# A change to a kernel

A Trainium2 kernel in raw Bass. Each change is traced through the code before it is run; then its result is given, and at the end why.

## The inputs

From the reference program:

~~~python
kernel_name = 'mk_flamingo_gated_d2_seqx_r4_67ae4e'
~~~

The reference program's inputs, by name, type and shape:

~~~text
x: float32 [16, 128, 256]
ctx_1024: float32 [16, 128, 256]
mask_BxS_ik0: int32 [16, 128]
g_xattn: float32 [2]
g_ffn: float32 [2]
L0_xattn_Wq: float32 [256, 256]
L0_xattn_bq: float32 [256]
L0_xattn_Wk: float32 [256, 256]
L0_xattn_bk: float32 [256]
L0_xattn_Wv: float32 [256, 256]
L0_xattn_bv: float32 [256]
L0_xattn_Wo: float32 [256, 256]
L0_xattn_bo: float32 [256]
L0_ffn_Wg: float32 [16, 256]
L0_ffn_W1: float32 [16, 256, 256]
L0_ffn_W2: float32 [16, 128, 256]
L0_ffn_Ws1: float32 [256, 512]
L0_ffn_Ws2: float32 [256, 256]
L1_xattn_Wq: float32 [256, 256]
L1_xattn_bq: float32 [256]
L1_xattn_Wk: float32 [256, 256]
L1_xattn_bk: float32 [256]
L1_xattn_Wv: float32 [256, 256]
L1_xattn_bv: float32 [256]
L1_xattn_Wo: float32 [256, 256]
L1_xattn_bo: float32 [256]
L1_ffn_router_w: float32 [256, 8]
L1_ffn_router_b: float32 [8]
L1_ffn_W1: float32 [8, 256, 1024]
L1_ffn_b1: float32 [8, 1024]
L1_ffn_W2: float32 [8, 1024, 256]
L1_ffn_b2: float32 [8, 256]
~~~

## The kernel

This version passes the check below. Parts that the changes do not touch are left out, as marked.

~~~python
from contextlib import ExitStack
import concourse.bass as bass
from concourse import mybir
F32 = mybir.dt.float32
BF16 = mybir.dt.bfloat16
I32 = mybir.dt.int32
U16 = mybir.dt.uint16
ALU = mybir.AluOpType
ACT = mybir.ActivationFunctionType
AX = mybir.AxisListType
P = 128
T = 16
D = 256
KT = D // P
# ... lines 15 to 20 left out
STAIR = 96 + P
# ... lines 22 to 27 left out
RUN_TILES = (47, 39)
# ... lines 29 to 36 left out
class Tile:
    def __init__(self, r, off, unroll=2):
        self.r, self.off, self.unroll = r, off, unroll
    def plus(self, k):
        return Tile(self.r, self.off + k, self.unroll)
    @property
    def v(self):
        return self.unroll * self.r + self.off
    @property
    def par(self):
        return self.off % 2
    @property
    def half(self):
        return self.unroll // 2 * self.r + self.off // 2
    @property
    def quarter(self):
        assert self.unroll == 4
        return self.r + self.off // 4
# ... lines 55 to 58 left out
def need(eng, sem, v):
    if isinstance(v, int) and v <= 0:
        return
    eng.wait_ge(sem, v)
# ... lines 63 to 68 left out
class Experts:
    def __init__(self, nc, eng, name, L):
        self.nc, self.eng, self.most = nc, eng, EXPERTS[L] - 1
        self.loaded = [eng.alloc_register(f"{name}{L}_{i}") for i in range(4)]
# ... lines 73 to 76 left out
    def fetch(self, table, j):
        self.eng.reg_load(self.loaded, table[0:1, bass.ds(j.v, 4)])
# ... lines 79 to 82 left out
    def last(self, scale, back=1):
        return self.bounded(self.eng.snap(self.kept[back - 1]), scale)
class Gate:
    def __init__(self, eng, passed):
        self.eng, self.passed, self.count, self.trips = eng, passed, 0, 1
    def __call__(self, *waits):
        for sem, v in waits:
            need(self.eng, sem, v)
        if not all(isinstance(v, int) for _, v in waits):
# ... lines 92 to 94 left out
        if self.count:
            self.eng.wait_ge(self.passed, self.count)
# ... lines 97 to 123 stand in the diff
def tiles(eng, n, first, last, step, gate=None, unroll=2):
    trips = (n - first - last) // unroll
    assert first + unroll * trips + last == n
    for i in range(first):
        step(Tile(0, i, unroll))
    if gate:
        gate.trips = trips
# ... lines 131 to 135 left out
        gate.trips = 1
    for i in range(n - last, n):
        step(Tile(0, i, unroll))
def build(nc, A, out):
    with ExitStack() as ctx:
        def sb(name, shape, dt=F32):
            return ctx.enter_context(nc.sbuf_tensor(name, shape, dt))
        def sem(name):
            return ctx.enter_context(nc.semaphore(name))
        def sem2(name):
            return [sem(f"{name}{i}") for i in range(2)]
# ... lines 147 to 155 left out
        gates = sb("gates", [P, 4])
# ... lines 157 to 166 left out
        slot = sb("slot", [P, 2, T], I32)
        best = sb("best", [P, 2, T])
        slot_pair = sb("slot_pair", [P, 2, 4], I32)
        taken = sb("taken", [P, 16])
        tail = sb("tail", [P, 16], I32)
        blank = sb("blank", [P, 2 * D + 2 * TAG], BF16)
        zeros = blank[:, 0:2 * D]
        choice = sb("choice", [P, 16 * 19 + 10])
# ... lines 175 to 181 stand in the diff
        ident = cf[:, 0:128]
        parity = cf[:, 128:130]
# ... lines 184 to 193 left out
        def part(cols):
            v = work[:, used[0]:used[0] + cols]
            used[0] += cols
            return v
        xn = [part(D) for _ in range(4)]
        xnT = [part(KT * P) for _ in range(4)]
        stage = part(SLAB[1])
        shared_cols = used[0]
# ... lines 202 to 209 stand in the diff
        mT, mrow = (part(P // 2).bitcast(BF16) for _ in range(2))
        ygot = [part(D) for _ in range(2)]
        xr = part(D)
        xs_tagged = [part(D + TAG) for _ in range(2)]
        xs = [v.bitcast(BF16) for v in xs_tagged]
# ... lines 215 to 264 left out
        qmask = arena[:, o:o + 2 * T * P].bitcast(I32)
        bias32 = arena[:, o + 2 * T * P:o + 2 * T * P + 8 * D].bitcast(F32)
        o = 7 * 2 * SLAB[1] + SLAB[1]
        qrow = arena[:, o:o + T * P].rearrange("p (t q) -> p t q", t=T)
# ... lines 269 to 283 left out
        const_in = sem("const_in")
        cf_in, cb_in, stairs_in, gate_in, mask_in = sem("cf_in"), sem("cb_in"), sem("stairs_in"), sem("gate_in"), sem("mask_in")
        wat_in = {n: sem("wat_in_" + n) for n in "qkvo"}
# ... lines 287 to 292 left out
        ones_ok = sem("ones_ok")
        st_ok, mv_ok, ve_ok, rstd_ok, xn_ok, pe_T, xnT_ok = (
            sem2(s) for s in ("st_ok", "mv_ok", "ve_ok", "rstd_ok", "xn_ok", "pe_T", "xnT_ok"))
        pe_k, pe_v, pe_q = sem("pe_k"), sem("pe_v"), sem("pe_q")
        k_ok, v_ok, q_ok = sem("k_ok"), sem("v_ok"), sem("q_ok")
        bias_ok, row_ok, qrow_ok = sem("bias_ok"), sem("row_ok"), sem("qrow_ok")
        pe_s, mx_ok, mh_ok, ml_ok, pe_mt, mt_ok = (sem(s) for s in ("pe_s", "mx_ok", "mh_ok", "ml_ok", "pe_mt", "mt_ok"))
        pe_e, exp_ok, pe_pv = sem("pe_e"), sem("exp_ok"), sem("pe_pv")
        ln_ok, rs_ok, o_ok, pe_o, x_ok = (sem(s) for s in ("ln_ok", "rs_ok", "o_ok", "pe_o", "x_ok"))
        hi_ok, lo_ok = sem2("hi_ok"), sem2("lo_ok")
        ahead_in, ahead_hi, ahead_lo = sem("ahead_in"), sem("ahead_hi"), sem("ahead_lo")
        pe_lg, lg_ok, kept_ok, xr_ok, xshi_ok, xs_ok = (
            sem(s) for s in ("pe_lg", "lg_ok", "kept_ok", "xr_ok", "xshi_ok", "xs_ok"))
        dve_link = sem("dve_link")
        picked, both_ok, pe_rank, rank_read, pair_ok = (
            sem(s) for s in ("picked", "both_ok", "pe_rank", "rank_read", "pair_ok"))
        expo_ok, m_ok, slot_ok, tail_ok = (sem(s) for s in ("expo_ok", "m_ok", "slot_ok", "tail_ok"))
        tail_out = sem2("tail_out")
        xthi_ok, xt_ok, index_ok = sem("xthi_ok"), sem("xt_ok"), sem("index_ok")
        scattered = sem2("scattered")
        sh_up, sh_sig, sh_h, sh_hi, sh_lo, sh_dn, sh_x = (
            sem("sh_" + s) for s in ("up", "sig", "h", "hi", "lo", "dn", "x"))
        sws_ok = sem("sws_ok")
# ... lines 316 to 322 stand in the diff
        added = [sem(f"added{i}") for i in range(4)]
        half_ok, cx_ok = sem("half_ok"), sem("cx_ok")
        now_ok = sem("now_ok")
        b2_in = sem("b2_in")
        stored = sem2("stored")
        gate_sem = {e: sem("gate_" + e) for e in ("act", "dve", "pe", "pool", "sp")}
        def fill_tails(eng, L, first, n, done):
            regs = [eng.alloc_register(f"tail{L}_{first}_{i}") for i in range(4)]
            for e in range(first, first + n, 4):
                eng.reg_load(regs, tail[0:1, e:e + 4])
                for r in regs:
                    after = nc.s_assert_within(eng.snap(r), 0, EXPERTS[L] * REGION - P,
                                               skip_runtime_bounds_check_because="a region has P rows more than tokens")
                    eng.dma_start(xg[L][bass.ds(after, P), :], blank[:].bitcast(I32) if L else zeros).then_inc(done, 16)
        block = ctx.enter_context(nc.Block())
        @block.sync
        def _(sp):
# ... lines 340 to 342 left out
            def load_x(t):
                sp.dma_start(at(x, t.v), A["x"][bass.ds(t.v, 1)].rearrange("a p d -> (a p) d")).then_inc(x_in[t.par], 16)
            def load_ctx(L, t):
                n = t.plus(T * L)
                need(sp, pe_v, n.v - 1)
                sp.dma_start(ctxT[t.par], A["ctxT"][bass.ds(t.v, 1)].rearrange("a p d -> (a p) d")).then_inc(ctx_in[t.par], 16)
            def load_stage(L, step):
                for tile, half, n in staged(L, step):
# ... lines 351 to 354 left out
                    sp.dma_start(stage[:, c], A[f"slab{L}"][tile][:, c]).then_inc(stage_in[half], 16)
            def load_ahead_stage(step):
                tile, half, k = AHEAD[step]
                need(sp, ahead_lo, k)
                sp.dma_start(stage[:, slab_half(1, 1)], A["slab1"][tile][:, slab_half(1, half)]).then_inc(ahead_in, 16)
            def load_wat(L, n):
                i = "qkvo".index(n)
                sp.dma_start(wat[:, i].rearrange("p k d -> p (k d)"), A[f"wat{L}"][i]).then_inc(wat_in[n], 16)
            def store(t):
                need(sp, x_ok, t.v + T + 1)
                sp.dma_start(out[bass.ds(t.v * P, P), :], at(x, t.v)).then_inc(stored[t.par], 16)
            def load_bias(L):
# ... lines 367 to 372 stand in the diff
            load_ctx(0, Tile(0, 0))
# ... lines 374 to 380 stand in the diff
            load_wat(0, "o")
            load_stage(0, 0)
            for d, s in small:
                sp.dma_start(d, s).then_inc(const_in, 16)
            for L in range(2):
# ... lines 386 to 393 stand in the diff
                        load_ctx(L, t.plus(2))
                        if L == 0:
                            need(sp, x_in[t.par], 16 * (t.half + 1))
                            load_x(t.plus(2))
                    if t.v:
                        load_stage(L, t.v)
                    if L == 0 and t.v in AHEAD:
                        load_ahead_stage(t.v)
                    if L == 0 and t.v == 3:
                        sp.dma_start(sstage, A["shared_w"]).then_inc(sw_in, 16)
                    some = SPARE[L] * P // T
                    if isinstance(t.v, int) and t.v == 0:
                        sp.wait_ge(zero_set, 1)
                    if L and isinstance(t.v, int) and t.v == 0:
                        sp.wait_ge(blank_ok, 1)
                    sp.dma_start(xg[L][bass.ds(some * t.v + EXPERTS[L] * REGION, some), :],
                                 blank[some * t.par:some * t.par + some, :].bitcast(I32) if L else zeros[0:some, :]).then_inc(zero_out, 16)
                    if L and inside(t, -3):
                        store(t.plus(-3))
# ... lines 413 to 434 left out
                def load_rows(J, L=L, s=s, row_of=row_of):
# ... lines 436 to 441 left out
                    for i in range(2):
                        sp.dma_start((rows_in if L else rows0)[J.par][:, i, :], xg[L][bass.ds(row_of(J, i), P), :]).then_inc(s[f"rows{J.par}"], 16)
                def load_ahead(J, L=L, load_rows=load_rows):
                    if not isinstance(J.v, int) or J.v + 2 < SLOT_TILES[L] // 2:
                        load_rows(J.plus(2))
# ... lines 447 to 452 stand in the diff
                if L:
                    sp.wait_ge(code_ok, 1)
                    sp.dma_start(b2, A["L1_ffn_b2"].rearrange("e d -> (e d)").partition_broadcast(P).rearrange("p (e d) -> p e d", e=8)).then_inc(b2_in, 16)
# ... lines 456 to 461 stand in the diff
            pool.memset(zeros[:], 0.0).then_inc(zero_set, 1)
# ... lines 463 to 466 left out
            def power(w, n):
                need(pool, ve_ok[w], n.v + 1)
                to = column_of(kept_rstd, n) if w else rstd[w][:]
                pool.tensor_tensor(to, vareps[w][:], mhalf[:], ALU.pow).then_inc(rstd_ok[w], 1)
            def split_lo(L, step):
                for tile, half, n in staged(L, step):
                    c = slab_half(L, half)
                    pool.wait_ge(hi_ok[half], n + 1)
                    if L and tile == 7:
                        pool.wait_ge(q_ok, T + T // 2 * (half + 1))
                    pool.tensor_tensor(wlo[L][:, tile, c], stage[:, c], whi[L][:, tile, c], ALU.subtract).then_inc(lo_ok[half], 1)
            def split_ahead(step):
                tile, half, k = AHEAD[step]
                c = slab_half(1, half)
                pool.wait_ge(ahead_hi, k + 1)
                pool.tensor_tensor(wlo[1][:, tile, c], stage[:, slab_half(1, 1)], whi[1][:, tile, c], ALU.subtract).then_inc(ahead_lo, 1)
            def split_shared(half):
                c = slice(half * NS // 2, (half + 1) * NS // 2)
# ... lines 485 to 498 stand in the diff
                pool.tensor_tensor(xs[t.par][:, D:2 * D], xr, xs[t.par][:, 0:D], ALU.subtract).then_inc(xs_ok, 1)
            def low_turned(t):
                need(pool, xnT_ok[1], t.v + 1)
                gate((xthi_ok, t.v + 1))
                pool.tensor_tensor(at(xT, t.v)[:, KT * P:], xnT[2 + t.par], at(xT, t.v)[:, 0:KT * P], ALU.subtract).then_inc(xt_ok, 1)
            def shared_low(t):
                pool.wait_ge(sh_hi, t.v + 1)
                pool.tensor_tensor(sh_hlo[t.par], sh_hid[t.par], sh_hhi[t.par], ALU.subtract).then_inc(sh_lo, 1)
            def scatter(L, t):
                n = t.plus(T * L)
                gate((xs_ok, n.v + 1), (pair_ok, n.half + 1))
                if L:
                    pool.wait_ge(tag_ok, t.v + 1)
                for c in range(2):
                    pool.indirect_dma_start(xg[L], bass.IndirectOffsetOnAxis(ap=slot_pair[:, c, t.v % 4:t.v % 4 + 1], axis=0),
                                            xs_tagged[t.par].bitcast(I32) if L else xs[t.par][:, 0:2 * D], None).then_inc(scattered[t.par], 16)
# ... lines 515 to 520 left out
            def add_rows(j):
                if j:
                    pool.wait_ge(added[(j - 1) % 4], 16 * ((j - 1) // 4 + 1))
                pool.wait_ge(scaled, j + 1)
                pool.indirect_dma_start(out, bass.IndirectOffsetOnAxis(ap=whom[:, j:j + 1], axis=0), yrow[j % 4 // 2][:, j % 2, :], None,
                                        compute_op=ALU.add).then_inc(added[j % 4], 16)
            for L in range(2):
                if L:
                    pool.wait_ge(cf_in, 16)
                    pool.tensor_copy(blank[:, 2 * D:2 * D + 2].bitcast(F32), ids[:, T:T + 1]).then_inc(blank_ok, 1)
                    for o in range(2):
# ... lines 532 to 545 stand in the diff
                    if inside(t, -1) and t.v < T:
                        if jobs or L == 0:
# ... lines 548 to 550 left out
                            split_ahead(t.v - 1)
# ... lines 552 to 572 stand in the diff
                            low_rows(L, k)
# ... lines 574 to 594 stand in the diff
            for o in stored:
# ... lines 596 to 603 stand in the diff
            gate = Gate(act, gate_sem["act"])
            def keys(L, t):
                n = t.plus(T * L)
                need(act, pe_k, n.v + 1)
                need(act, pe_e, 4 * n.v - 4)
                for a in range(2):
                    i = act.activation(kbd[t.par][:, :, a, :], bank[6][:, 0:D].rearrange("p (m t) -> p m t", m=KT), ACT.Copy,
                                       scale=parity[:, a:a + 1])
                i.then_inc(k_ok, 1)
# ... lines 613 to 619 stand in the diff
                               bank[6][:, D:2 * D].rearrange("p (n c w) -> p n c w", c=2, w=HD), ACT.Copy).then_inc(v_ok, 1)
            def queries(t):
                need(act, pe_q, t.v + 1)
                need(act, pe_e, 4 * t.v - 4)
                act.activation(qT[t.par], bank[6][:, 0:D], ACT.Copy, scale=1.0 / 4).then_inc(q_ok, 1)
            def xnT_copy(w, L, t):
# ... lines 626 to 634 left out
                act.activation(xnT[2 * w + t.par], bank[5][:, w * D:(w + 1) * D], ACT.Copy).then_inc(xnT_ok[w], 1)
            def high_rows(L, t):
                n = t.plus(T * L)
                gate((kept_ok, n.v + 1), (xs_ok, n.v), (scattered[t.par], 32 * n.half))
                act.activation(xr, at(x, t.v), ACT.Identity, scale=kept_rstd[:, bass.ds(t.v, 1)],
                               bias=kept_shift[:, bass.ds(t.v, 1)]).then_inc(xr_ok, 1)
                need(act, xr_ok, n.v + 1)
                act.activation(xs[t.par][:, 0:D], xr, ACT.Copy).then_inc(xshi_ok, 1)
                if L:
                    act.wait_ge(fade_ok, t.half + 1)
                    act.activation(xs_tagged[t.par][:, D:D + TAG], tags[:, t.v, :], ACT.Copy).then_inc(tag_ok, 1)
# ... lines 646 to 681 left out
            def split_hi(L, tile, half, n):
                c = slab_half(L, half)
                act.wait_ge(stage_in[half], 16 * (n + 1))
                if L and tile in (6, 7):
                    act.wait_ge(qrow_ok, 1)
                    act.wait_ge(bias_ok, 4)
# ... lines 688 to 692 left out
            act.wait_ge(gate_in, 16)
            act.activation(tgate[:], gates[:], ACT.Tanh).then_inc(set_ok, 1)
            act.wait_ge(cf_in, 16)
            for L in range(2):
                act.add_instruction(mybir.InstLoadActFuncSet(name=nc.get_next_instruction_name(), act_func_set_id=LN_EXP, ins=[], outs=[]))
                if L == 0:
# ... lines 699 to 704 stand in the diff
                def fade(k):
                    need(act, less_ok, k // 2 + 1)
                    act.activation(tags[:, k:k + 2, 2], less, ACT.Exp).then_inc(fade_ok, 1)
                def attend(t, L=L):
                    rows = rows_at(t)
                    if inside(t, 1):
                        xnT_copy(0, L, t.plus(1))
                    if inside(t, -3) and t.v < T + 1:
# ... lines 713 to 735 stand in the diff
                        queries(t.plus(1))
                    if inside(t, 0):
                        max_copy(L, t)
                        for k in rows:
                            high_rows(L, k)
                        exps(L, t)
                        for i, job in enumerate(staged(L, t.v)):
# ... lines 743 to 805 left out
        def _(dve):
            gate = Gate(dve, gate_sem["dve"])
# ... lines 808 to 812 left out
            def moments(w, L, t, *waits):
                n = t.plus(T * L)
                gate(*waits)
                dve.bn_stats(stats[w][:], at(x, t.v)).then_inc(st_ok[w], 1)
                gate((st_ok[w], n.v + 1))
                dve.bn_aggr(meanvar[w][:], stats[w][:]).then_inc(mv_ok[w], 1)
                need(dve, mv_ok[w], n.v + 1)
                dve.tensor_scalar(vareps[w][:], meanvar[w][:, 1:2], EPS, None, ALU.add).then_inc(ve_ok[w], 1)
# ... lines 821 to 850 left out
            def divide(L, t):
# ... lines 852 to 857 left out
                dve.scalar_tensor_tensor(out=oT, in0=oT, scalar=2.0, in1=rsum, op0=ALU.add, op1=ALU.mult).then_inc(o_ok, 1)
# ... lines 859 to 862 left out
            def bias_high(L, half):
                c = slice(2 * D * half, 2 * D * (half + 1))
                if half:
                    dve.wait_ge(set_ok, 1)
                    link(dve.tensor_scalar(bias32[:, 3 * D:4 * D], bias32[:, 3 * D:4 * D], tgate[:, L:L + 1], None, ALU.mult))
                else:
                    dve.wait_ge(bv_in, 16 * (L + 1))
                link(dve.tensor_copy(bias3[:, c], bias32[:, c]))
                dve.tensor_tensor(bias32[:, c], bias32[:, c], bias3[:, c], ALU.subtract).then_inc(dve_link, 1)
                links[0] += 1
            def bias_low(L, half):
                c = slice(2 * D * half, 2 * D * (half + 1))
                dve.wait_ge(dve_link, links[0])
                dve.tensor_copy(bias3[32:64, c], bias32[32:64, c])
                link(dve.tensor_copy(bias3[64:128, c], bias32[64:128, c]))
# ... lines 878 to 889 stand in the diff
                need(dve, pe_lg, n.v + 1)
# ... lines 891 to 896 left out
            def choose(L, t, part):
                n, E = t.plus(T * L), EXPERTS[L]
                pair, rest, tmp, ohs, prod, both, m, m3, r = chosen(L)
                oh, at4, rank = ohs[t.v // 2 % 2], t.v % 4, tmp
# ... lines 901 to 933 left out
            def shared_low(t):
                need(dve, sh_hi, t.v + 1)
                dve.tensor_tensor(sh_hlo[t.par], sh_hid[t.par], sh_hhi[t.par], ALU.subtract).then_inc(sh_lo, 1)
            def shared_x(t):
                need(dve, sh_dn, t.v + 1)
                need(dve, xr_ok, t.v + 1)
                dve.scalar_tensor_tensor(out=at(x, t.v), in0=bank[2 + t.par][:, 0:D], scalar=tgate[:, 2:3],
                                         in1=at(x, t.v), op0=ALU.mult, op1=ALU.add).then_inc(sh_x, 1)
# ... lines 942 to 950 left out
            for L in range(2):
                def loaded(t, L=L):
                    return (x_in[t.par], 16 * (t.half + 1)) if L == 0 else (cx_ok, t.v + 1)
                def pads(L=L):
                    for i in range(2):
                        dve.memset(vpad[i], 0.0).then_inc(ones_ok, 1)
                    dve.memset(mrow, 0.0).then_inc(ones_ok, 1)
                t0, t1 = Tile(0, 0), Tile(0, 1)
# ... lines 959 to 979 stand in the diff
                    pads()
# ... lines 981 to 983 left out
                    dve.tensor_copy(tags[:, :, 0], ids[:, 0:T])
# ... lines 985 to 990 stand in the diff
                dve.wait_ge(ones_ok, 3 * (L + 1))
                if L:
                    dve.wait_ge(qrow_ok, 1)
                    queries(t0)
                def attend(t, L=L, loaded=loaded):
                    def last(k, *parts):
                        for part in parts:
                            choose(L, Tile(0, k), part)
# ... lines 999 to 1018 left out
                    if step_is(t, T - 1, T):
                        moments(1, L, t.plus(-1), (x_ok, t.v + T * L))
                    if L == 0 and t.v == T:
# ... lines 1022 to 1041 stand in the diff
                            shared(pair_of(2))
                        logits(L, t.plus(-2))
                    elif t.v == T + 1:
                        last(12, 2, 3)
# ... lines 1046 to 1048 left out
                        last(14, 0, 1)
                    elif t.v == T + 2:
# ... lines 1051 to 1056 stand in the diff
                dve.tensor_copy(tail[:, 0:E], taken[:, 0:E]).then_inc(tail_ok, 1)
                small = [rsmall[:, i * T:(i + 1) * T] for i in range(16)]
                count, whole = small[8][:, 0:E], small[9].bitcast(I32)[:, 0:E]
                link(dve.tensor_tensor(count, taken[:, 0:E], region[:, 0:E], ALU.subtract))
# ... lines 1061 to 1065 left out
                step, a = 1, 0
                while step < E:
                    dve.tensor_copy(ends[1 - a][:, 0:step], ends[a][:, 0:step])
                    link(dve.tensor_tensor(ends[1 - a][:, step:E], ends[a][:, step:E], ends[a][:, 0:E - step], ALU.add))
                    step, a = 2 * step, 1 - a
# ... lines 1071 to 1073 left out
                link(dve.tensor_tensor(over, starts[:, 0:nj].unsqueeze(2).to_broadcast([P, nj, E]),
                                       ends[a].unsqueeze(1).to_broadcast([P, nj, E]), ALU.is_ge))
                link(dve.tensor_tensor(skip, over, count.unsqueeze(1).to_broadcast([P, nj, E]), ALU.mult))
                te_f, row_f = rtmp[0][:, 512:512 + nj], rtmp[0][:, 576:576 + nj]
                dve.tensor_reduce(te_f, over, AX.X, ALU.add)
                link(dve.tensor_reduce(row_f, skip, AX.X, ALU.add))
                dve.tensor_scalar(tile_expert[:, 0:nj], te_f, float(E - 1), None, ALU.min)
# ... lines 1081 to 1090 stand in the diff
                    dve.tensor_scalar(tile_code[:], te_f, -1.0, float(E), ALU.mult, ALU.add).then_inc(code_ok, 1)
                def weights_begin(L=L, E=E, small=small):
                    dve.tensor_tensor(small[1], best[:, 1, :], best[:, 0, :], ALU.subtract).then_inc(m_ok, 1)
                    if L == 0:
                        dve.tensor_tensor(rtmp[0][:, 0:T * E].rearrange("p (t e) -> p t e", t=T),
                                          logit.rearrange("p (t e) -> p t e", t=T),
                                          best[:, 0, :].unsqueeze(2).to_broadcast([P, T, E]), ALU.subtract).then_inc(m_ok, 1)
# ... lines 1098 to 1144 left out
                def weigh(j, s=s):
                    which, code, fade = (row_tags[j.off // 2 % 2][:, :, k] for k in range(3))
# ... lines 1147 to 1207 left out
        def _(pe):
            gate = Gate(pe, gate_sem["pe"])
            def turn_x(w, L, t):
                need(pe, xn_ok[w], t.plus(T * L).v + 1)
                for k in range(KT):
                    i = pe.transpose(bank[5][:, w * D + k * P:w * D + (k + 1) * P], xn[2 * w + t.par][:, k * P:(k + 1) * P], ident)
                i.then_inc(pe_T[w], 1)
# ... lines 1215 to 1221 stand in the diff
                        pe.matmul(to, wat[:, 1, k, m * P:(m + 1) * P], ctxT[t.par][:, k * P:(k + 1) * P], start=(k == 0), stop=False)
                    i = pe.matmul(to, bias3[:, D + m * P:D + (m + 1) * P], terms, start=False, stop=True)
                i.then_inc(pe_k, 1)
# ... lines 1225 to 1231 stand in the diff
                pe.matmul(to, terms, bias3[:, 2 * D:3 * D], start=False, stop=True).then_inc(pe_v, 1)
# ... lines 1233 to 1240 stand in the diff
                        pe.matmul(to, wat[:, 0, k, m * P:(m + 1) * P], xnT[t.par][:, k * P:(k + 1) * P], start=(k == 0), stop=False)
# ... lines 1242 to 1245 left out
            def hide(turned, last):
                for b in range(4):
                    for i in range(4):
                        first = turned * STAIR + 96 - 32 * b
# ... lines 1250 to 1308 left out
            def bank7_read(L, residuals, routed, ranked):
                need(pe, x_ok, T * L + residuals)
                need(pe, lg_ok, T * L + routed)
                need(pe, rank_read, T // 2 * L + ranked)
# ... lines 1313 to 1318 left out
            def rank(L, t):
                n, E = t.plus(T * L), EXPERTS[L]
                both = chosen(L)[5]
                need(pe, both_ok, n.half + 1)
                ranks, totals = bank[7][:, D + 32:D + 32 + 2 * E], bank[7][:, D + 96:D + 96 + E]
                pe.matmul(ranks, earlier, both, start=True, stop=False, skip_group_check=True)
                pe.matmul(ranks[:, E:2 * E], onesb, both[:, 0:E], start=False, stop=True, skip_group_check=True)
                pe.matmul(totals, onesb, both[:, 0:E], start=True, stop=False, skip_group_check=True)
                i = pe.matmul(totals, onesb, both[:, E:2 * E], start=False, stop=True, skip_group_check=True)
                i.then_inc(pe_rank, 1)
# ... lines 1329 to 1335 left out
            def idle(n):
                with pe.Fori(0, n):
                    for _ in range(2):
                        pe.matmul(bank[7][:], zeros[:, 0:P], zeros, start=True, stop=True)
# ... lines 1340 to 1368 left out
                    shared_down(t.plus(-2))
# ... lines 1370 to 1402 stand in the diff
                        proj_q(L, t.plus(1))
# ... lines 1404 to 1407 left out
                    if inside(t, 1):
                        proj_v(L, t.plus(1))
                    if L == 0 and v == T:
# ... lines 1411 to 1417 stand in the diff
                        need(pe, mt_ok, t.plus(T * L).v + 1)
                        turn_x(0, L, t.plus(2))
                    if inside(t, -2) and v >= T - 1:
                        need(pe, mt_ok, min(v + 1, T) + T * L)
                        if v >= T:
                            need(pe, xnT_ok[1], v - 2 + T * L)
                        turn_x(1, L, t.plus(-2))
                    if v == T - 1:
# ... lines 1426 to 1435 stand in the diff
                        need(pe, mt_ok, t.plus(T * L).v + 1)
                        turn_x(1, L, t.plus(-2))
                    if v == T:
# ... lines 1439 to 1441 left out
                        bank7_read(L, T, 14, 6)
# ... lines 1443 to 1586 left out
SMALL = 3
# ... lines 1588 to 1595 left out
    for L in range(2):
# ... lines 1597 to 1600 left out
    for L in range(2):
# ... lines 1602 to 1637 left out
~~~

## The check

Each version is built for the chip and then run in the instruction-level simulator with its race detector on. The run must end, and the outputs must be finite and agree with the reference within bounds. A version can fail by a data race, a semaphore race, a deadlock, NaN or inf, wrong values, a read of memory that it has not written, or a refusal by the build. The simulator fills memory that was never written with NaN and refuses most reads of bytes that still belong to an earlier tile.

## Change 1, to the kernel above

~~~diff
--- before.py
+++ after.py
@@ -97,27 +97,25 @@
 def slab_half(L, half):
     return slice(half * SLAB[L] // 2, (half + 1) * SLAB[L] // 2)
 AHEAD = {step: (10 + k // 2, k % 2, k) for k, step in enumerate((0, 1, 2, 3, 4, 8, 9, 10, 11, 12, 13, 14))}
-ALONE = {9: (9, 0, T + 8), 11: (9, 1, T + 8), 13: (7, 0, T + 9), 15: (7, 1, T + 9)}
+ALONE = {6: (6, 0, T + 6), 7: (6, 1, T + 6), 8: (8, 0, T + 7), 9: (8, 1, T + 7), 10: (9, 0, T + 8), 11: (9, 1, T + 8),
+         12: (7, 0, T + 9), 15: (7, 1, T + 9)}
 def staged(L, step):
     if L == 0:
         return [(step, half, step) for half in range(2)]
-    if step < 8:
-        return [(step + step // 7, half, T + step) for half in range(2)]
+    if step < 6:
+        return [(step, half, T + step) for half in range(2)]
     return [ALONE[step]] if step in ALONE else []
 def inside(t, k):
     return not isinstance(t.v, int) or 0 <= t.v + k < T
 def step_is(t, *steps):
     return isinstance(t.v, int) and t.v in steps
-LATE = 14
-ROWS_LAST = {16: (9, 10), 17: (11, 12), 18: (13, 14, 15)}
+ROWS_LAST = {16: (10, 11), 17: (12, 13), 18: (14, 15)}
 def rows_at(t):
     if t.v in ROWS_LAST:
         return [Tile(0, k) for k in ROWS_LAST[t.v]]
-    return [t.plus(-7)] if inside(t, -7) else []
+    return [t.plus(-6)] if inside(t, -6) else []
 def rows_sent(t):
-    if t.v in ROWS_LAST:
-        return ([Tile(0, 8)] if t.v == T else []) + rows_at(t)
-    return [t.plus(-8)] if inside(t, -8) else []
+    return [t.plus(-7)] if inside(t, -7) and t.v < T else []
 def pair_of(q):
     return [Tile(0, q), Tile(0, q + 1)]
 LEFT = [[Tile(0, q), Tile(0, q + 1)] for q in range(8, T, 2)]
@@ -175,7 +173,7 @@
         top = sb("top", [P, 2, 8])
         place = sb("place", [P, 2, 8], mybir.dt.uint32)
         gsel = sb("gsel", [P, 2, T])
-        slot_now = sb("slot_now", [P, 2], I32)
+        slot_now = sb("slot_now", [P, 2, 2], I32)
         tile_row = sb("tile_row", [P, 48], I32)
         tile_expert = sb("tile_expert", [P, 48], I32)
         tile_code = sb("tile_code", [P, SLOT_TILES[1]])
@@ -202,8 +200,8 @@
         kbd = [part(KT * 2 * P).rearrange("p (m a t) -> p m a t", m=KT, a=2) for _ in range(2)]
         probT = [part(GH * P) for _ in range(4)]
         qT = [part(KT * P) for _ in range(2)]
+        ctxT = [part(KT * P) for _ in range(2)]
         vpad = [part(H // 2 * VB) for _ in range(2)]
-        ctxT = [part(KT * P) for _ in range(2)]
         oT = part(KT * P)
         rsum = part(D)
         rowmax = bank[0][:, 0:H].rearrange("p (i c) -> p i c", i=4)
@@ -316,7 +314,7 @@
         ex = [{s: sem(f"ex{L}_{s}") for s in
                ("rows0", "rows1", "pe_rT", "rT", "up", "upb", "sig", "h", "ha", "hi", "lo", "dn", "y") + (() if L else ("out0", "out1"))}
               for L in range(2)]
-        got = sem("got")
+        got = sem2("got")
         blank_ok, code_ok, less_ok, fade_ok, tag_ok = (sem(s) for s in ("blank_ok", "code_ok", "less_ok", "fade_ok", "tag_ok"))
         tags_read, same_ok, inverse_ok, weight_ok, scaled = (
             sem(s) for s in ("tags_read", "same_ok", "inverse_ok", "weight_ok", "scaled"))
@@ -367,6 +365,7 @@
                 need(sp, bias_ok, 2 * L)
                 sp.dma_start(bias32, A[f"bias{L}"].partition_broadcast(P)).then_inc(bv_in, 16)
             load_x(Tile(0, 0))
+            sp.dma_start(gates[:], A["gates"].partition_broadcast(P)).then_inc(gate_in, 16)
             sp.dma_start(cf[:], A["cf"]).then_inc(cf_in, 16)
             load_bias(0)
             load_wat(0, "k")
@@ -374,7 +373,6 @@
             sp.dma_start(cb[:].bitcast(U16), A["cb"]).then_inc(cb_in, 16)
             sp.dma_start(stairs.bitcast(U16), A["stairs"]).then_inc(stairs_in, 16)
             load_wat(0, "q")
-            sp.dma_start(gates[:], A["gates"].partition_broadcast(P)).then_inc(gate_in, 16)
             load_x(Tile(0, 1))
             load_wat(0, "v")
             load_ctx(0, Tile(0, 1))
@@ -386,8 +384,7 @@
                 if L:
                     for o in range(2):
                         sp.wait_ge(ex[0][f"out{o}"], 16 * SLOT_TILES[0] // 4)
-                    load_ctx(1, Tile(0, 0))
-                    load_ctx(1, Tile(0, 1))
+                    sp.wait_ge(got[0], 32)
                     load_stage(1, 0)
                 def attend(t, L=L):
                     if not isinstance(t.v, int) or t.v + 2 < T:
@@ -447,6 +444,8 @@
                 load_rows(Tile(0, 0))
                 load_rows(Tile(0, 1))
                 if L == 0:
+                    load_ctx(1, Tile(0, 0))
+                    load_ctx(1, Tile(0, 1))
                     sp.wait_ge(sh_up, T)
                     load_bias(1)
                     sp.dma_start(qmask, A["qmask"].partition_broadcast(P)).then_inc(mask_in, 16)
@@ -456,6 +455,8 @@
                 tiles(sp, SLOT_TILES[L] // 2, 2, 2, load_ahead)
             for s in stored:
                 sp.wait_ge(s, 16 * T // 2)
+            for i, o in enumerate(added):
+                sp.wait_ge(o, 16 * len(range(i, RUN_TILES[1], 4)))
         @block.gpsimd
         def _(pool):
             gate = Gate(pool, gate_sem["pool"])
@@ -485,14 +486,14 @@
                 pool.wait_ge(sws_ok, 1)
                 pool.tensor_tensor(slo[:, c], sstage[:, c], shi[:, c], ALU.subtract).then_inc(sws_ok, 1)
             def fetch(t):
-                gate((got, 32 * t.v), (cx_ok, t.v - 1))
+                gate((got[t.par], 32 * t.half), (cx_ok, t.v - 1))
                 if t.v == 1:
                     pool.wait_ge(pe_s, 4 * T)
-                pool.tensor_copy(slot_now[:].unsqueeze(2), slot[:, :, bass.ds(t.v, 1)]).then_inc(now_ok, 1)
+                pool.tensor_copy(slot_now[:, t.par].unsqueeze(2), slot[:, :, bass.ds(t.v, 1)]).then_inc(now_ok, 1)
                 gate((now_ok, t.v + 1))
                 for c in range(2):
                     pool.indirect_dma_start(gathered[t.par][c], None, y,
-                                            bass.IndirectOffsetOnAxis(ap=slot_now[:, c:c + 1], axis=0)).then_inc(got, 16)
+                                            bass.IndirectOffsetOnAxis(ap=slot_now[:, t.par, c:c + 1], axis=0)).then_inc(got[t.par], 16)
             def low_rows(L, t):
                 n = t.plus(T * L)
                 gate((xshi_ok, n.v + 1))
@@ -532,14 +533,11 @@
                         pool.wait_ge(ex[0][f"out{o}"], 16 * SLOT_TILES[0] // 4)
                     pool.wait_ge(index_ok, 1)
                     fetch(Tile(0, 0))
-                    pool.wait_ge(bias_ok, 4)
-                    pool.wait_ge(qrow_ok, 1)
+                    fetch(Tile(0, 1))
                 power(0, Tile(0, T * L))
                 if L:
-                    fetch(Tile(0, 1))
+                    fetch(Tile(0, 2))
                 power(0, Tile(0, T * L + 1))
-                if L:
-                    fetch(Tile(0, 2))
                 def attend(t, L=L):
                     made, sent = rows_at(t), rows_sent(t)
                     jobs = staged(L, t.v - 1) if 1 <= t.v < T else []
@@ -552,21 +550,20 @@
                         if L == 0 and t.v in (6, 7):
                             split_shared(t.v - 6)
                         pool.wait_ge(pe_pv, T * L + t.v)
-                    if L and t.v < T:
+                    early = L and inside(t, 3) and not sent and len(jobs) != 1
+                    if L:
                         for k in sent:
                             scatter(L, k)
-                    if L and inside(t, 3) and len(jobs) != 1:
+                    if early:
                         fetch(t.plus(3))
                     if inside(t, 2):
                         power(0, t.plus(T * L + 2))
                     if inside(t, -2) and t.v < T:
                         power(1, t.plus(T * L - 2))
-                    if t.v == T:
-                        power(1, t.plus(T * L - 1))
-                    if L == 0 and t.v < T:
+                    if L == 0:
                         for k in sent:
                             scatter(L, k)
-                    if L and inside(t, 3) and len(jobs) == 1:
+                    if L and inside(t, 3) and not early:
                         fetch(t.plus(3))
                     if t.v < T:
                         for k in made:
@@ -574,21 +571,21 @@
                     if t.v == T - 1:
                         power(1, t.plus(T * L - 1))
                         split_lo(L, t.v)
-                    if t.v == T:
-                        scatter(L, sent[0])
-                        low_rows(L, made[0])
+                        scatter(L, made[0])
+                    if t.v >= T:
+                        for i, k in enumerate(made):
+                            if L == 0:
+                                low_rows(L, k)
+                            scatter(L, k)
+                            if t.v == T and i == 0:
+                                power(1, t.plus(T * L - 1))
+                            if L == 0 and t.v == T + 2:
+                                for q in LEFT[0] if i == 0 else LEFT[1] + LEFT[2] + LEFT[3]:
+                                    shared_low(q)
                     if L == 0:
                         for k in {T: (13, 14), T + 1: (15,)}.get(t.v, (t.v - 3,)):
                             if 0 <= k < T:
                                 low_turned(Tile(0, k))
-                    if t.v >= T:
-                        for i, k in enumerate(made):
-                            if (i or t.v > T) and not (L and k.v >= LATE):
-                                low_rows(L, k)
-                            scatter(L, k)
-                            if L == 0 and t.v == T + 2:
-                                for q in LEFT[i] + (LEFT[i + 1] if i == 2 else []):
-                                    shared_low(q)
                 tiles(pool, T + LAG, T + LAG, 0, attend, gate)
                 if L == 0:
                     tiles(pool, SLOT_TILES[0] // 2, 2, 2, store_y)
@@ -596,8 +593,6 @@
                 pool.wait_ge(o, 16 * T // 2)
             for j in range(RUN_TILES[1]):
                 add_rows(j)
-            for i, o in enumerate(added):
-                pool.wait_ge(o, 16 * len(range(i, RUN_TILES[1], 4)))
             gate.close()
         @block.scalar
         def _(act):
@@ -613,7 +608,7 @@
             def values(L, t):
                 n = t.plus(T * L)
                 need(act, pe_v, n.v + 1)
-                if inside(t, 1):
+                if inside(t, 1) and not (L and t.v == 0):
                     need(act, pe_k, n.v + 2)
                 need(act, pe_pv, n.v - 1)
                 act.activation(vpad[t.par].rearrange("p (n c w) -> p n c w", c=3, w=HD)[:, :, 0:3:2, :],
@@ -699,6 +694,9 @@
                     xnT_copy(0, L, Tile(0, 0))
                 keys(L, Tile(0, 0))
                 if L:
+                    act.wait_ge(ones_ok, 3 * (L + 1))
+                    values(L, Tile(0, 0))
+                    keys(L, Tile(0, 1))
                     xnT_copy(0, L, Tile(0, 0))
                 else:
                     queries(Tile(0, 0))
@@ -713,23 +711,23 @@
                         xnT_copy(1, L, t.plus(-3))
                     if t.v == T + 1:
                         xnT_copy(1, L, t.plus(-2))
-                    if inside(t, 1):
+                    if inside(t, 1) and not (L and t.v == 0):
                         keys(L, t.plus(1))
-                    if inside(t, 0):
+                    if inside(t, 0) and not (L and t.v == 0):
                         values(L, t)
                     if L == 0 and t.v == T:
                         shared(pair_of(0))
                     if t.v == T:
                         xnT_copy(1, L, t.plus(-2))
-                    if L and t.v >= 7 and (t.v % 2 or t.v >= T):
-                        fade({T: 10, T + 1: 12, T + 2: 14}.get(t.v, t.v - 7))
+                    if L and t.v >= 6 and (t.v % 2 == 0 or t.v >= T):
+                        fade({T: 10, T + 1: 12, T + 2: 14}.get(t.v, t.v - 6))
                     last = 0 if t.v < T else len(rows) if L else 1
                     for k in rows[:last]:
                         high_rows(L, k)
                     if L == 0 and t.v >= T:
                         shared(pair_of(2 * (t.v - T) + 2))
-                        for k in rows[1:2]:
-                            high_rows(L, k)
+                        if t.v < T + 2:
+                            high_rows(L, rows[1])
                     if inside(t, -1) and t.v < T:
                         inverse_sums(L, t.plus(-1))
                     if L == 0 and inside(t, 1):
@@ -878,12 +876,15 @@
                 link(dve.tensor_tensor(bias32[64:128, c], bias32[64:128, c], bias3[64:128, c], ALU.subtract))
                 dve.tensor_copy(bias3[64:128, c], bias32[64:128, c]).then_inc(bias_ok, 1)
             def combine(t):
-                need(dve, got, 32 * (t.v + 1))
+                need(dve, got[t.par], 32 * (t.half + 1))
                 for c, done in enumerate((half_ok, cx_ok)):
                     dve.scalar_tensor_tensor(out=at(x, t.v), in0=gathered[t.par][c], scalar=gsel[:, c, bass.ds(t.v, 1)],
                                              in1=at(x, t.v), op0=ALU.mult, op1=ALU.add).then_inc(done, 1)
                     if c == 0:
                         need(dve, half_ok, t.v + 1)
+            def rows_low(t):
+                dve.wait_ge(xshi_ok, T + t.v + 1)
+                dve.tensor_tensor(xs[t.par][:, D:2 * D], xr, xs[t.par][:, 0:D], ALU.subtract).then_inc(xs_ok, 1)
             def logits(L, t):
                 n, E = t.plus(T * L), EXPERTS[L]
                 pair = chosen(L)[0][:, t.par, :]
@@ -959,21 +960,19 @@
                 if L == 0:
                     pads()
                     moments(0, L, t0, loaded(t0))
-                    bias_high(L, 0)
                     normalise(0, L, t0)
-                    bias_low(L, 0)
-                    moments(0, L, t1, loaded(t1))
-                    bias_high(L, 1)
+                    for half in range(2):
+                        bias_high(L, half)
+                        bias_low(L, half)
+                        if half == 0:
+                            moments(0, L, t1, loaded(t1))
                     normalise(0, L, t1)
-                    bias_low(L, 1)
                     dve.wait_ge(cf_in, 16)
                     link(dve.tensor_copy(taken[:, 0:EXPERTS[L]], region[:, 0:EXPERTS[L]]))
                 else:
                     for half in range(2):
                         bias_high(L, half)
                         bias_low(L, half)
-                    dve.wait_ge(mask_in, 16)
-                    dve.tensor_scalar(qrow.rearrange("p t q -> p (t q)"), qmask, 0.0, 0.25, ALU.not_equal, ALU.mult).then_inc(qrow_ok, 1)
                     for o in range(2):
                         dve.wait_ge(ex[0][f"out{o}"], 16 * SLOT_TILES[0] // 4)
                     link(dve.tensor_copy(taken[:, 0:EXPERTS[L]], region[:, 0:EXPERTS[L]]))
@@ -985,6 +984,8 @@
                     combine(t0)
                     moments(0, L, t0, loaded(t0))
                     normalise(0, L, t0)
+                    dve.wait_ge(mask_in, 16)
+                    dve.tensor_scalar(qrow.rearrange("p t q -> p (t q)"), qmask, 0.0, 0.25, ALU.not_equal, ALU.mult).then_inc(qrow_ok, 1)
                     combine(t1)
                     moments(0, L, t1, loaded(t1))
                     normalise(0, L, t1)
@@ -1022,20 +1023,16 @@
                         shared(pair_of(0))
                     if t.v < T:
                         if t.v % 2 and t.v >= 5:
-                            last(t.v - 5, 0)
-                        if t.v % 2 == 0 and t.v >= 6:
-                            last(t.v - 6, 1)
+                            last(t.v - 5, 0, 1)
                     if step_is(t, T - 1, T):
                         normalise(1, L, t.plus(-1))
                     if t.v == T - 1:
                         divide(L, t)
                     if t.v <= T and inside(t, -3):
                         logits(L, t.plus(-3))
-                    if t.v < T and t.v % 2 and t.v >= 7:
-                        last(t.v - 7, 2, 3)
-                    if t.v == T - 1:
-                        last(10, 1)
-                    elif t.v == T:
+                    if t.v < T and t.v % 2 == 0 and t.v >= 6:
+                        last(t.v - 6, 2, 3)
+                    if t.v == T:
                         last(10, 2, 3)
                         last(12, 0, 1)
                         if L == 0:
@@ -1051,6 +1048,9 @@
                         last(14, 2, 3)
                         if L == 0:
                             shared(pair_of(6))
+                    if L and t.v >= T:
+                        for k in rows_at(t):
+                            rows_low(k)
                 tiles(dve, T + LAG, T + LAG, 0, attend, gate)
                 E, nj = EXPERTS[L], SLOT_TILES[L]
                 dve.wait_ge(rank_read, T // 2 * (L + 1))
@@ -1081,10 +1081,6 @@
                 link(dve.tensor_tensor(row_f, row_f, starts[:, 0:nj], ALU.add))
                 dve.tensor_scalar(tile_row[:, 0:nj], row_f, float(E * REGION + (SPARE[L] - 1) * P), None,
                                   ALU.min).then_inc(slot_ok, 1)
-                if L:
-                    for k in range(LATE, T):
-                        dve.wait_ge(xshi_ok, T + k + 1)
-                        dve.tensor_tensor(xs[k % 2][:, D:2 * D], xr, xs[k % 2][:, 0:D], ALU.subtract).then_inc(xs_ok, 1)
                 def before_row(i, E=E):
                     return rtmp[i][:, 0:2 * T * (E - 1)].rearrange("p (j e) -> p j e", e=E - 1)
                 if L:
@@ -1215,7 +1211,7 @@
             def proj_k(L, t):
                 n = t.plus(T * L)
                 need(pe, ctx_in[t.par], 16 * (n.half + 1))
-                need(pe, q_ok, n.v)
+                need(pe, q_ok, T if n.v == T + 1 else n.v)
                 for m in range(KT):
                     to = bank[6][:, m * P:(m + 1) * P]
                     for k in range(KT):
@@ -1225,7 +1221,9 @@
             def proj_v(L, t):
                 n = t.plus(T * L)
                 need(pe, ctx_in[t.par], 16 * (n.half + 1))
-                need(pe, q_ok, n.v + 1)
+                need(pe, q_ok, n.v if L and t.v == 0 else n.v + 1)
+                if L and t.v == 0:
+                    need(pe, k_ok, n.v + 1)
                 to = bank[6][:, D:2 * D]
                 for k in range(KT):
                     pe.matmul(to, ctxT[t.par][:, k * P:(k + 1) * P], wat[:, 2, k, :], start=(k == 0), stop=False)
@@ -1233,8 +1231,9 @@
             def proj_q(L, t):
                 n = t.plus(T * L)
                 need(pe, xnT_ok[0], n.v + 1)
-                need(pe, k_ok, n.v + 1)
-                need(pe, v_ok, n.v)
+                first = L and t.v == 0
+                need(pe, k_ok, n.v + 2 if first else n.v + 1)
+                need(pe, v_ok, n.v + 1 if first else n.v)
                 for m in range(KT):
                     to = bank[6][:, m * P:(m + 1) * P]
                     for k in range(KT):
@@ -1370,33 +1369,45 @@
             pe.wait_ge(zero_set, 1)
             for L in range(2):
                 t0, t1 = Tile(0, 0), Tile(0, 1)
-                idle(12)
                 if L == 0:
+                    idle(4)
                     pe.wait_ge(cf_in, 16)
                     turn_x(0, L, t0)
                     pe.wait_ge(cb_in, 16)
+                    idle(4)
+                else:
+                    idle(6)
                 pe.wait_ge(wat_in["k"], 16 * (L + 1))
                 pe.wait_ge(bias_ok, 2 * L + 1)
                 proj_k(L, t0)
                 if L:
-                    idle(12)
+                    pe.wait_ge(wat_in["v"], 16 * (L + 1))
+                    pe.wait_ge(bias_ok, 2 * L + 2)
+                    proj_v(L, t0)
+                    need(pe, v_ok, T + 1)
+                    proj_k(L, t1)
+                    idle(6)
                     turn_x(0, L, t0)
-                    idle(4)
+                    idle(1)
                 pe.wait_ge(wat_in["q"], 16 * (L + 1))
                 proj_q(L, t0)
-                pe.wait_ge(wat_in["v"], 16 * (L + 1))
-                pe.wait_ge(bias_ok, 2 * L + 2)
-                proj_v(L, t0)
-                proj_k(L, t1)
-                need(pe, xnT_ok[0], T * L + 1)
-                turn_x(0, L, t1)
-                pe.wait_ge(wat_in["o"], 16 * (L + 1))
-                if L == 0:
-                    pe.wait_ge(const_in, 16 * SMALL)
-                def attend(t, L=L):
+                def late(t, L=L):
+                    if L == 0:
+                        pe.wait_ge(wat_in["v"], 16 * (L + 1))
+                        pe.wait_ge(bias_ok, 2 * L + 2)
+                        proj_v(L, t)
+                        proj_k(L, t.plus(1))
+                    need(pe, xnT_ok[0], T * L + 1)
+                    turn_x(0, L, t.plus(1))
+                    pe.wait_ge(wat_in["o"], 16 * (L + 1))
+                    if L == 0:
+                        pe.wait_ge(const_in, 16 * SMALL)
+                def attend(t, L=L, late=late):
                     v = t.v
                     if inside(t, 0):
                         score(L, t)
+                    if v == 0:
+                        late(t)
                     if inside(t, -1) and v < T:
                         weigh_v(L, t.plus(-1))
                     if inside(t, 1):
@@ -1411,7 +1422,7 @@
                         for q in pair_of(0):
                             shared(q)
                     if inside(t, -1):
-                        bank7_read(L, v - 1, max(0, v - 3), max(0, (v - 6) // 2))
+                        bank7_read(L, v - 1, max(0, v - 3), max(0, (v - 5) // 2))
                         proj_o(L, t.plus(-1))
                     if inside(t, 2):
                         proj_k(L, t.plus(2))
@@ -1426,10 +1437,8 @@
                         weigh_v(L, t)
                     if inside(t, -1):
                         need(pe, x_ok, v + T * L)
-                    if v % 2 and 7 <= v < T:
-                        rank(L, t.plus(-7))
-                    if v == T:
-                        rank(L, Tile(0, 10))
+                    if v % 2 == 0 and 6 <= v <= T:
+                        rank(L, t.plus(-6))
                     if v <= T and inside(t, -3):
                         route(L, t.plus(-3))
                     if inside(t, -2) and v < T - 1:
~~~

### Trace

1. The diff, hunk by hunk.
- Top: `ALONE`/`staged` for L=1, `ROWS_LAST`, `rows_at` (t-6), `rows_sent` (t-7, only below T); `LATE` goes.
- `slot_now` becomes [P,2,2]; `got` becomes two semaphores.
- `ctxT` is placed before `vpad` in `work`.
- SP: `gates` DMA earlier; `load_ctx(1, 0/1)` moves into the layer-0 expert phase; wait on `got[0]`; `added` waits move from Pool to SP.
- Pool: `fetch` by parity and in new places; waits on `bias_ok`, `qrow_ok` removed; scatters and `power(1, 15)` reordered at T-1 and T; `shared_low` and `low_turned` reordered.
- ACT: L=1 `values(0)` and `keys(1)` before the loop; `fade` and `high_rows` steps shifted.
- DVE: `combine` by parity, new `rows_low`, bias and qrow order, `choose` parts one step earlier.
- PE: bank 6 waits, idle counts, `late`, `rank` at even steps, `bank7_read` count.

2. Stage sequence. Half 0 takes n = T..T+5 at steps 0-5, then T+6, T+7, T+8, T+9 at steps 6, 8, 10, 12. Half 1 takes the same numbers, ending at 7, 9, 11, 15. Each half counts up by one, so `stage_in[half]` at 16*(n+1) matches. Tile 6's high split still waits for `qrow_ok` and `bias_ok` on ACT, and `split_lo` follows `hi_ok`. Closed.

3. Split `got`. Can a later fetch meet an earlier wait? `fetch(2)` gates on `got[0]` >= 32 and `cx_ok` >= 1 before issuing, so 32 on `got[0]` can only be both DMAs of `fetch(0)`. `combine(0)` needs 32, `combine(2)` 64, `combine(15)` `got[1]` 256. `slot_now[:, par]` is rewritten only after that parity's fetch landed. Two DMAs share one semaphore, but the full 32 is required, as the Trainium skill's DMA page asks. `fetch(f)` overwrites `gathered` of f-2 after `cx_ok` >= f-1. Closed.

4. `ctxT` in the expert phase: `load_ctx` at n=16 needs `pe_v` 15 and at n=17 `pe_v` 16, so the earlier contents are spent. Whether expert buffers overlap the new columns is in lines left out. Left open.

5. PE start of L=1 on bank 6. `proj_k(0)`; `proj_v(0)` after `k_ok` 17; `proj_k(1)` after `v_ok` 17; `proj_q(0)` after `k_ok` 18. ACT runs `keys(0)`, `values(0)`, `keys(1)` with `pe_k` 17, `pe_v` 17, `pe_k` 18. `ones_ok` 6 comes from DVE's `pads()`, ahead of `combine`. No cycle, and no ACT read of bank 6 meets a PE write. Closed.

6. Choose and rank. DVE at odd t >= 5 runs `last(t-5, 0, 1)`: t=5 pair 0, t=7 pair 2, t=15 pair 10. At even t >= 6 it runs `last(t-6, 2, 3)`: t=6 pair 0, t=14 pair 8. PE ranks pair v-6 at v = 6..16 even. `bank7_read` at v=7 asks (7-5)//2 = 1 and at v=9 asks 2, equal to the ranks issued. Closed.

7. Rows handed out by Pool. `rows_sent(t)` gives rows 0..8 at t = 7..15; step T-1 adds `scatter(L, made[0])`, row 9; T gives 10, 11; T+1 gives 12, 13; T+2 gives 14, 15. Every row is sent once. `scatter` requires `(pair_ok, n.half + 1)`. Middle: row 5 at t=12 needs 3, and pair 4 finishes at DVE step 10. Row 8 at t=15 needs 5, and pair 8 finishes at DVE step 14. Row 9 also needs 5. Closed up to T-1.

8. Step T, layer 0, on Pool. `made` is rows 10, 11. The loop does `low_rows(L, 10)`, then `scatter(L, 10)`, then `if t.v == T and i == 0: power(1, t.plus(T * L - 1))`. Row 10 has half 5, so the scatter waits for `pair_ok` >= 6, the sixth pair. Which DVE instruction supplies the sixth? Slots need ranks, and PE issues the rank of pair 10 only at v == T. DVE calls the rank-consuming parts for pair 10 only as `last(10, 2, 3)` under `if t.v == T`. The body of `choose` is left out, yet parts 0 and 1 precede `rank`, which waits for `both_ok`, so a slot pair cannot be ready in them.

9. What stands before `last(10, 2, 3)` on DVE at step T? The call `moments(1, L, t.plus(-1), ...)` for tile 15, then `if step_is(t, T - 1, T): normalise(1, L, t.plus(-1))`, tile 15 again. Normalising needs the reciprocal deviation, which Pool's `power` writes into `kept_rstd` with `rstd_ok[1]`. Has Pool made that value already? At t = 15, `inside(t, -2)` gives tile 13, and the T-1 block's `power(1, t.plus(T * L - 1))` gives tile 14. Tile 15 comes only from the call at T, now behind `scatter(L, 10)`. The old separate `if t.v == T: power(1, t.plus(T * L - 1))`, ahead of all the step-T scatters, is deleted.

10. The cycle is therefore: Pool `scatter(0, row 10)` waits for `pair_ok` 6; DVE gives it in `last(10, 2, 3)`; DVE is held earlier in its queue at `normalise(1, 0, 15)` on `rstd_ok[1]` 16; Pool gives that in `power(1, 15)`, after the scatter. Could either side go around? The gate's wait sits in Pool's stream before the indirect DMAs, and the Trainium skill describes the VectorE and GpSimdE queues as strict FIFO. The body of `normalise` is left out, but `xn` and `kept_ok` for tile 15 have no other visible path from `rstd`; ACT's `high_rows` waits on `kept_ok`, not on `rstd_ok`. The cycle stands.

11. Remaining places. `rows_low` at L=1 waits `xshi_ok` T+k+1 on DVE. ACT makes rows 10 and 11 in step T, and row 11's `high_rows` needs `xs_ok` 27, supplied by `rows_low(10)`, so it alternates properly. `shared_low` for `LEFT` pairs still covers all four pairs at T+2. The SP waits on `added` have the same totals as before. `late` puts `score(0)` ahead of the wait on `const_in`; what `score` reads is left out.

12. Weighing: the open overlap in step 4 and the operands in step 11 are only possible faults. The order in steps 8 to 10 is met in layer 0 at step T on every schedule, before any of the layer-1 changes run. The forecast is that Pool and DVE wait on each other and the run does not end.

Verdict before the run: it deadlocks (chance of passing: 5 in 100).

### Result

The version deadlocked.

~~~text
DeadlockException: Deadlock detected!
simulate(): machine quiescent with 5 timeline(s) still parked — deadlock:
  Core 0: DVE waits for PL, PL waits for DVE.
  The program has branches, so an instruction said to be still to come may never run.
  Core 0: DVE is stuck at I-5026 (EventSemaphore, just before kernel.py:824): rstd_ok1 (Sem130) is 15 and must be >= 16. PL I-1153 (TensorTensor, kernel.py:471) would add 1, but comes 4 instructions after I-1147, where PL is stuck; 16 more instructions would add to it.
  Core 0: PL is stuck at I-1147 (RegisterMove, just before kernel.py:514): pair_ok (Sem178) is 5 and must be >= 6. DVE I-5042 (TensorCopy, kernel.py:928) would add 1, but comes 10 instructions after I-5026, where DVE is stuck; 10 more instructions would add to it.
  Core 0: SP is stuck at I-233 (TensorLoad, kernel.py:330): tail_ok (Sem182) is 0 and must be >= 1. DVE I-5153 (TensorCopy, kernel.py:1057) would add 1, but comes 76 instructions after I-5026, where DVE is stuck; 1 more instruction would add to it.
  Core 0: ACT is stuck at I-2688 (EventSemaphore, just before kernel.py:671): sh_h (Sem192) is 2 and must be >= 3. DVE I-5061 (TensorTensor, kernel.py:934) would add 1, but comes 21 instructions after I-5026, where DVE is stuck; 13 more instructions would add to it.
  Core 0: PE is stuck at I-9898 (EventSemaphore, just before kernel.py:1332): lg_ok (Sem168) is 13 and must be >= 14. DVE I-5031 (TensorScalarPtr, kernel.py:894) would add 1, but comes 4 instructions after I-5026, where DVE is stuck; 18 more instructions would add to it.
~~~

## Trying a fix

Step 10 of the trace found this cycle: DVE, just before line 824, needs `rstd_ok1` 16 while it is 15; PL, just before line 514, needs `pair_ok` 6 while it is 5. Pool must issue `power(1, t.plus(T * L - 1))` at step T before the first scatter.

~~~diff
--- before.py
+++ after.py
@@ -573,4 +573,6 @@
                         split_lo(L, t.v)
                         scatter(L, made[0])
+                    if t.v == T:
+                        power(1, t.plus(T * L - 1))
                     if t.v >= T:
                         for i, k in enumerate(made):
@@ -578,6 +580,4 @@
                                 low_rows(L, k)
                             scatter(L, k)
-                            if t.v == T and i == 0:
-                                power(1, t.plus(T * L - 1))
                             if L == 0 and t.v == T + 2:
                                 for q in LEFT[0] if i == 0 else LEFT[1] + LEFT[2] + LEFT[3]:
~~~

With `power` ahead of the loop, `rstd_ok1` reaches 16, DVE passes `normalise` and `last(10, 2, 3)` can give `pair_ok` 6. Layer 1 needs the same order, because `rows_low(10)` also follows `normalise`. The number of increments is unchanged. The risks are faults the deadlock hid: the moved `ctxT` against left-out expert buffers, and the layer-1 start without Pool's waits on `bias_ok` and `qrow_ok`. Passing is more likely than not. Chance of passing: 73 in 100.

The patched version failed with a data race.

~~~text
RaceCondition: Single-core race (core 0)
WRITE(work) without proper synchronization with prior op READ(work) which is Pool instruction #159, but this WRITE is only synchronized with Pool instructions through #158.
Prior Instruction I-1231 :  PL TensorTensor wait:S[xthi_ok]>=16 out=[dt.bfloat16@arena_set+32512:[[65536, 128], [1, 256]]] in=[dt.float32@work_set+1792:[[11760, 128], [1, 256]], dt.bfloat16@arena_set+32256:[[65536, 128], [1, 256]]] op=AluOpType.subtract  update:S[xt_ok]++1
Current Instruction I-2813 : ACT Activation wait:S[ex0_pe_rT]>=3 out=[dt.bfloat16@work_set+3104:[[23520, 128], [1, 512]]] in=[dt.bfloat16@bank0_set:[[1024, 128], [1, 512]], 0, 1, 0] func=ActivationFunctionType.Copy  update:S[ex0_rT]++1
~~~

### A second try, on top of the first

The first fault is gone; a second one that it hid now shows. ACT's write at `ex0_pe_rT` 3 starts at bf16 3104, float 1552 of `work`, covers 512 bf16, so reaches float 1807. Pool #159 reads `xnT` from 1792, so 16 floats overlap. ACT is synchronized only through #158. The Pool read is `low_turned` of tile 15, `xthi_ok` 16. The dictionary names T + 1 for tile 15, but at T + 2 the default `t.v - 3` is 15 again, so it runs twice. Before the change, step T + 2 still had `low_rows` after the repeat. The change puts the block behind the loop, leaving the repeat last, with nothing later for ACT to wait on. A repair must drop that redundant call; moving the block back could delay `low_rows` of row 10, which row 11 now awaits.

~~~diff
--- before.py
+++ after.py
@@ -584,5 +584,5 @@
                                     shared_low(q)
                     if L == 0:
-                        for k in {T: (13, 14), T + 1: (15,)}.get(t.v, (t.v - 3,)):
+                        for k in {T: (13, 14), T + 1: (15,), T + 2: ()}.get(t.v, (t.v - 3,)):
                             if 0 <= k < T:
                                 low_turned(Tile(0, k))
~~~

Tile 15 is now turned once, at T + 1, ahead of `low_rows` for rows 14 and 15; `high_rows(15)` waits for `xs_ok` 15, so ACT's later write is ordered behind the read. `xt_ok` ends at 16 instead of 17, which would hang only a left-out wait for 17; that is unlikely, since tiles count to 16. The main risk is layer 1 and the expert buffers beside the moved `ctxT`, not reached yet. Chance of passing: 74 in 100.

The patched version passed the check.

The run confirms that both faults are gone; the patched version was not run on a chip. The patch cures them and gives up only the place of `power` behind row 10's scatter. "A repair must drop that redundant call" is too strong. The first try's "must" is too strong as well: an earlier sixth pair would also break the reported cycle, in layer 0.

## Why change 1 failed

The deciding rule comes from the code's order and the first message: a wait blocks the later instructions of its engine. The Trainium skill gives both queues as strict FIFO, so a chip would hang too. Before the change, `if t.v == T: power(1, t.plus(T * L - 1))` stood ahead of every step-T scatter.

The second fault's rule is that a wait on an earlier Pool operation orders nothing behind that operation's successors. The repeated `low_turned` was harmless while a later `low_rows` that ACT waits for covered it.

The trace in hindsight. The forecast was right, by the true cause. Steps 8 to 10 decided it. They inferred the omitted bodies of `choose` and `normalise`, and the message confirms the increments and waits.

Step 11 is false where it says row 11 needs `xs_ok` 27, "supplied by `rows_low(10)`, so it alternates properly". In layer 1 Pool's `scatter` of row 10 also needs 27, and `rows_low(10)` stands in DVE's queue after the `normalise` of tile 15, whose `power` stood behind that scatter. That is a second cycle (not run), removed in the patched version.

Step 12 leaves this second cycle out, and no step weighs the second `low_turned` of tile 15 at T + 2, which raced once the deadlock was gone. The patched version keeps the moved `ctxT` of step 4 and the `score` order of step 11 and passed, so neither was a fault that the check finds.

To carry over. When a change moves a producer such as `power` behind a gated scatter, follow the gate's count to its supplier's place in the other engine's queue, and check whether an earlier wait there needs the moved producer. Repeat this for each semaphore in the gate and for each layer. When a block moves to the end of a step, list what it runs at the last step, and check that a later wait still covers its reads.
